# A change to a kernel

A Trainium2 kernel in raw Bass. Each change is traced through the code before it is run; then its result is given, and at the end why.

## The inputs

From the reference program:

~~~python
kernel_name = 'mk_gnn_preln_d2_gnn_r8_5c9940'
~~~

The reference program's inputs, by name, type and shape:

~~~text
x: float32 [6250, 160]
src: int32 [206250]
dst: int32 [206250]
edge_attr_4: float32 [206250, 4]
edge_attr_64: float32 [206250, 64]
node_vec1: float32 [6250, 1]
L0_gnn_lin1_ws: float32 [64, 64]
L0_gnn_lin1_wv: float32 [32, 32]
L0_gnn_fc_w1: float32 [64, 64]
L0_gnn_fc_w2: float32 [64, 224]
L0_gnn_sc_ws: float32 [64, 96]
L0_gnn_sc_wv: float32 [32, 32]
L0_gnn_lin2_ws: float32 [96, 96]
L0_gnn_lin2_wv: float32 [128, 32]
L1_gnn_wm000: float32 [64, 1, 64]
L1_gnn_wm011: float32 [64, 1, 32]
L1_gnn_wm101: float32 [32, 1, 32]
L1_gnn_wm110: float32 [32, 1, 64]
L1_gnn_lm0: float32 [64, 64]
L1_gnn_lm1: float32 [32, 32]
L1_gnn_wu000: float32 [64, 64, 64]
L1_gnn_wu011: float32 [64, 32, 32]
L1_gnn_wu101: float32 [32, 64, 32]
L1_gnn_wu110: float32 [32, 32, 64]
L1_gnn_lu0: float32 [64, 64]
L1_gnn_lu1: float32 [32, 32]
~~~

## The kernel

This version passes the check below. Parts that the changes do not touch are left out, as marked.

~~~python
import concourse.bass as bass
from concourse import mybir
from contextlib import ExitStack
FP32 = mybir.dt.float32
I32 = mybir.dt.int32
BF16 = mybir.dt.bfloat16
ALU = mybir.AluOpType
ACT = mybir.ActivationFunctionType
AX = mybir.AxisListType
P = 128
NODES, EDGES = 6250, 206250
S, V = 64, 32
D = S + 3 * V
TILES = 49
NPAD = P * TILES
ROWS = NPAD + P
# ... lines 17 to 24 left out
GT = 4
WIN = 32
REACH = P // 5
BLOCK = NSUB * P // 2
HT = 2 * GT
RING = 4
HALVES = 202
EIT = HALVES // 2
GROUPS = 2 * HALVES
# ... lines 34 to 46 left out
YROW = 5 * D
EPS = 1e-5
def wait_from(eng, sem, value):
    if not (isinstance(value, int) and value < 1):
        eng.wait_ge(sem, value)
# ... lines 52 to 65 left out
    return bass.AP(tensor=row.tensor, offset=row.offset + start * unit,
                   ap=[lanes, [step * unit, count], [unit, size]])
# ... lines 68 to 73 left out
    mult = lambda o, a, b: nc.vector.tensor_tensor(o, a, b, ALU.mult)
# ... lines 75 to 86 left out
    def sem(name):
        made.append(nc.alloc_semaphore(prefix + name))
        return made[-1]
# ... lines 90 to 94 left out
def store_parts(sp, table, parts, i, rows, stored):
    for c in range(parts):
        sp.dma_start(table[:, bass.ds(2 * i, 2), c, :], rows[V * c:V * c + V, :].rearrange("v (b n) -> v b n", b=2)).then_inc(stored, 16)
# ... lines 98 to 106 left out
def input_nodes(nc, io, scratch, SC, X, BAD, rel, delta, attr, bucket, slot, lane):
    with ExitStack() as ctx:
        sb = lambda n, s, d=FP32: ctx.enter_context(nc.sbuf_tensor(n, s, d))
        sem = phase_sems(nc, ctx)
# ... lines 111 to 114 left out
        a = sb("n1_a", [P, TILES])
# ... lines 116 to 129 left out
        up = sb("w_up", [P, GROUPS])
        good = sb("w_good", [P, 1])
# ... lines 132 to 138 stand in the diff
        src_in, spare_set, split, slots_ready = sem("w_src_in"), sem("w_spare_set"), sem("w_split"), sem("w_slots_ready")
        rel_ready, rrel_ready, delta_ready = sem("w_rel_ready"), sem("w_rrel_ready"), sem("w_delta_ready")
# ... lines 141 to 144 left out
        zeroed, w_zeroed, w_scaled = sem("n1_zeroed"), sem("n1_w_zeroed"), sem("n1_w_scaled")
# ... lines 146 to 148 left out
        h0_ready, h0_out, cleared = sem("n1_h0"), sem("n1_h0_out"), pool_dma_sem(nc, "n1_cleared")
# ... lines 150 to 152 left out
        def _(sp):
# ... lines 154 to 156 left out
            sp.dma_start(base[:, :], io["dst_first"].to_broadcast([P, GROUPS])).then_inc(dst_in, 16)
# ... lines 158 to 166 left out
            sp.dma_start(X[:, NSUB:TILES, :], x[:, NSUB:TILES, :]).then_inc(x_in, 16)
# ... lines 168 to 170 left out
            for a0, a1 in ((0, 96), (96, 101)):
                sp.dma_start(scratch["rel_row"].rearrange("(a b) e -> a (b e)", b=2)[a0:a1, :],
                             rrel[a0:a1, :, :].rearrange("a g e -> a (g e)")).then_inc(rel_out, 16)
            def rows(i):
                sp.wait_ge(h0_ready, i * NSUB + NSUB)
                sp.dma_start(h0_rows[:, bass.ds(i * NSUB, NSUB), :], H0[:, :, :]).then_inc(h0_out, 16)
# ... lines 177 to 181 left out
        def _(pool):
# ... lines 183 to 186 left out
            nc.gpsimd.memset(zero[:, :], 0.0).then_inc(zeroed, 1)
            pool.wait_ge(zeroed, 1)
# ... lines 189 to 191 left out
            for b in range(0, ROWS // P - 4 + 1, 4):
                pool.wait_ge(h_ready, b // 8 + 1)
                pool.dma_start(table[:, b:b + 4, :], zero[:, 0:4 * TROW].rearrange("p (b d) -> p b d", b=4)).then_inc(cleared, 16)
                n += 1
            rest = ROWS // P % 4
            pool.dma_start(table[:, ROWS // P - rest:ROWS // P, :],
                           zero[:, 0:rest * TROW].rearrange("p (b d) -> p b d", b=rest)).then_inc(cleared, 16)
            pool.dma_start(scratch["H0"][NPAD:ROWS, :], zero[:, 0:D]).then_inc(cleared, 16)
            pool.dma_start(scratch["Y"][NPAD:ROWS, :], zero[:, 0:YROW]).then_inc(cleared, 16)
            pool.wait_ge(cleared, 16 * (n + 3))
# ... lines 202 to 243 left out
        def _(dve):
# ... lines 245 to 285 left out
            def window(u):
                if u == 0:
# ... lines 288 to 290 left out
                    nc.vector.tensor_tensor(rel[:, :, :], dst[:, :, :], starts, ALU.subtract).then_inc(rel_ready, 1)
                elif u == 1:
                    nc.vector.tensor_tensor(rrel[:, :, :], rdst[:, :, :], rdst[:, :, 0:1].to_broadcast([101, GT, GT * P]),
                                            ALU.subtract).then_inc(rrel_ready, 1)
                    nc.vector.memset(delta[:, 0:1], 0.0).then_inc(first_set, 1)
                    nc.vector.tensor_tensor(delta[:, 1:GROUPS], base[:, 1:GROUPS], base[:, 0:GROUPS - 1],
                                            ALU.subtract).then_inc(delta_ready, 1)
                elif u == 2:
                    dve.wait_ge(first_set, 1)
                    dve.wait_ge(delta_ready, 1)
                    nc.vector.tensor_scalar(up[:, :], delta[:, :], 0.0, None, ALU.is_ge).then_inc(links, 1)
# ... lines 302 to 304 left out
                    nc.vector.tensor_scalar(low[:, :, :], rel[:, :, :], 0.0, None, ALU.is_ge).then_inc(links, 1)
                elif u == 3:
                    nc.vector.tensor_scalar(high[:, :, :], rel[:, :, :], float(REACH - 1), None, ALU.is_le).then_inc(links, 1)
# ... lines 308 to 351 left out
def messages_by_window(nc, io, scratch, BAD, rel, delta, attr):
    with ExitStack() as ctx:
        sb = lambda n, s, d=FP32: ctx.enter_context(nc.sbuf_tensor(n, s, d))
        sem = phase_sems(nc, ctx)
        pb = lambda n, s: ctx.enter_context(nc.psum_tensor(n, s, FP32))
        src = sb("e1_src", [P, 2, HT], I32)
        bases = sb("e1_bases", [1, GROUPS], I32)
        CY = sb("e1_cy", [P, RING, P])
        cy_lane, cy_col = sb("e1_cy_lane", [P, 1]), sb("e1_cy_col", [P, P])
# ... lines 361 to 367 stand in the diff
        nodes = sb("e1_nodes", [P, WIN])
        fc1 = sb("e1_fc1", [P, P])
        fc2 = sb("e1_fc2", [P, 448])
# ... lines 371 to 376 stand in the diff
        gathered = [pool_dma_sem(nc, f"e1_gathered{k}") for k in range(RING)]
        hid_done, hid_ready, w_done = sem("e1_hid_done"), sem("e1_hid_ready"), sem("e1_w_done")
        eq_ready, st_ready, pr_ready, sum_done = sem("e1_eq"), sem("e1_st"), sem("e1_pr"), sem("e1_sum")
# ... lines 380 to 386 stand in the diff
            with eng.If(eng.value_load(BAD[0:1, 0:1], min_val=0, max_val=EPAD + P * GROUPS) < 1):
                run()
        @blk.sync
        def _(sp):
            def clear(i):
                sp.dma_start(m_parts[bass.ds(i, 1), :, :].rearrange("o p d -> (o p) d"), zero[:, :]).then_inc(cleared, 16)
            def half(i, k):
# ... lines 394 to 396 left out
                sp.dma_start(src[:, k, :], io["src_col"][bass.ds(h, 1), :, :].rearrange("h p t -> (h p) t")).then_inc(src_in[k], 16)
                wait_from(sp, hid_done, h - 1)
                sp.dma_start(es[:, k, :], io["es"][bass.ds(h, 1), :, :].rearrange("h p t -> (h p) t")).then_inc(es_in[k], 16)
            def run():
                sp.wait_ge(zeroed, 1)
                sp.dma_start(cy_lane[:, :], io["carry_lane"]).then_inc(w_in, 16)
                sp.dma_start(cy_col[:, :], io["carry_col"]).then_inc(w_in, 16)
                sp.wait_ge(w_zeroed, 2)
                sp.dma_start(fc2[0:64, 0:224], io["fc_w2"]).then_inc(w_in, 16)
                sp.dma_start(fc2[64:P, 224:448], io["fc_w2"]).then_inc(w_in, 16)
                sp.dma_start(fc1[0:64, 0:64], io["fc_w1"]).then_inc(w_in, 16)
                sp.dma_start(fc1[64:P, 64:P], io["fc_w1"]).then_inc(w_in, 16)
                def body(i):
                    for k in range(2):
                        half(i, k)
                    if not isinstance(i, int):
                        clear(i - 1)
                iterate(sp, EIT, body)
                sp.wait_ge(cleared, 16 * (EIT - 1))
            fast(sp, run)
        @blk.gpsimd
        def _(pool):
# ... lines 419 to 428 left out
            nc.gpsimd.memset(zero[:, :], 0.0).then_inc(zeroed, 1)
            def run():
                nc.gpsimd.memset(fc1[:, :], 0.0).then_inc(w_zeroed, 1)
                nc.gpsimd.memset(fc2[:, :], 0.0).then_inc(w_zeroed, 1)
                nc.gpsimd.iota(nodes[:, :], [[1, WIN]], base=0, channel_multiplier=0,
                               allow_small_or_imprecise_dtypes=True).then_inc(nodes_set, 1)
                iterate(pool, EIT, lambda i: [gathers(i, k, g) for k in range(2) for g in range(2)])
            fast(pool, run)
        @blk.scalar
        def _(act):
# ... lines 439 to 443 left out
            def window(q, g):
                act.wait_ge(sum_done, q + 1)
                wait_from(act, stored, 16 * (q - 1))
                nc.scalar.activation(W[:, g, :], pS[g][:, :], ACT.Copy).then_inc(window_ready, 1)
            def store(q, g):
# ... lines 449 to 451 left out
                act.dma_start(scratch["T"][bass.ds(start, WIN), :].rearrange("n (c d) -> c n d", c=4), W[:, g, :]).then_inc(stored, 16)
# ... lines 453 to 464 left out
            def run():
                act.dma_start(bases[:, :], io["dst_first"]).then_inc(bases_in, 16)
                act.wait_ge(bases_in, 16)
                iterate(act, EIT, body, 2)
                windows_of(GROUPS - 2)
                window(GROUPS - 1, 1)
                store(GROUPS - 2, 0)
                store(GROUPS - 1, 1)
                act.wait_ge(stored, 16 * GROUPS)
            fast(act, run)
        @blk.tensor
        def _(pe):
# ... lines 477 to 489 left out
            def sums(i, k, g):
                q = 4 * i + 2 * k + g
                if g == 0:
                    pe.wait_ge(st_ready, 2 * i + k + 1)
# ... lines 494 to 504 left out
                else:
                    pe.wait_ge(window_ready, q)
                    nc.tensor.matmul(pS[g][:, :], CY[:, 2 * k + g, :], W[:, 1 - g, :], start=False, stop=True,
                                     skip_group_check=True).then_inc(sum_done, 1)
            def body(i):
                for k in range(2):
                    hidden(i, k)
                    if not (isinstance(i, int) and i + k == 0):
                        groups_of(i if k else i - 1, 1 - k)
            def groups_of(i, k):
                for g in range(2):
                    weights(i, k, g)
                    if not (isinstance(i, int) and i + k + g == 0):
                        sums(i if (k or g) else i - 1, k if g else 1 - k, 1 - g)
            def run():
                pe.wait_ge(w_scaled, 1)
                iterate(pe, EIT, body, 2)
                groups_of(EIT - 1, 1)
                sums(EIT - 1, 1, 1)
            fast(pe, run)
        @blk.vector
        def _(dve):
            def onehots(i, k):
# ... lines 528 to 540 stand in the diff
                dve.wait_ge(gathered[2 * k + g], 16 * GT * (i + 1))
                wait_from(dve, sum_done, 4 * i + 2 * k + g - 1)
                for m in range(2):
                    slot = GT * g + 2 * m
                    dve.wait_ge(w_done, 2 * (4 * i + 2 * k + g) + m + 1)
                    edge_products(nc, PR[:, slot:slot + 2, :], pW[slot // 2][:, :].rearrange("p (t w) -> p t w", t=2),
                                  G[:, 2 * k + g, 2 * m:2 * m + 2, :]).then_inc(pr_ready, 2)
            def run():
# ... lines 549 to 554 stand in the diff
    with ExitStack() as ctx:
        sb = lambda n, s, d=FP32: ctx.enter_context(nc.sbuf_tensor(n, s, d))
        sem = phase_sems(nc, ctx)
# ... lines 558 to 563 left out
        a = sb("n2_a", [P, TILES])
# ... lines 565 to 593 left out
        def run(eng, body):
            for i in range(3):
                body(i, True, i >= 1, i >= 2)
            with eng.Fori(3, NIT) as i:
                body(i, True, True, True)
            body(NIT, False, True, True)
            body(NIT + 1, False, False, True)
        @blk.sync
        def _(sp):
            def tables(i, tiles):
                for u in tiles:
# ... lines 605 to 607 left out
                    sp.dma_start(TT[:, u, :], t_rows[:, bass.ds(i * NSUB + u, 1), :].rearrange("p o d -> p (o d)")).then_inc(t_in[u], 16)
# ... lines 609 to 621 left out
            def rows(i, part):
# ... lines 623 to 628 left out
                sp.dma_start(y_rows[:, bass.ds(i * NSUB + first, end - first), :], YT[:, first:end, :]).then_inc(y_out[part], 16)
# ... lines 630 to 739 left out
        def _(dve):
# ... lines 741 to 753 left out
            def combine(i, u):
# ... lines 755 to 758 left out
                part = lambda c, block: row[:, column(c, block):column(c, block) + V]
                nc.vector.tensor_tensor(AG[:, k, S:96], part(1, W4[0]), part(2, W4[1]), ALU.add).then_inc(dot_ready, 1)
# ... lines 761 to 772 left out
            def norm_step(i, step):
# ... lines 774 to 778 left out
                if step == 0:
# ... lines 780 to 782 left out
                    nc.vector.tensor_tensor(four(sc[:, :, 96:192]), four(sc[:, :, 96:192]),
                                            gate[:, :, S:96].unsqueeze(2).to_broadcast([P, NSUB, 3, V]), ALU.mult).then_inc(chain, 1)
# ... lines 785 to 813 left out
            def scalar_parts(i, u):
# ... lines 815 to 819 left out
                nc.vector.tensor_copy(blocks(YT[:, u, :], S, D + V, 3, V),
                                      pYs[k][:, 128:160].unsqueeze(1).to_broadcast([P, 3, V])).then_inc(y_dve, 1)
# ... lines 822 to 825 left out
def second_by_window(nc, io, scratch, BAD, bucket, slot, lane, PART):
    with ExitStack() as ctx:
        sb = lambda n, s, d=FP32: ctx.enter_context(nc.sbuf_tensor(n, s, d))
# ... lines 829 to 835 stand in the diff
        MS = sb("e2_ms", [P, RING, GT, MW])
        BIN = sb("e2_bin", [P, 2, GT, BUCKETS], BF16)
        HIT = sb("e2_hit", [P, GT, BUCKETS])
        rank = sb("e2_rank_of", [P, GT])
        place = sb("e2_place", [P, GT])
        rows = sb("e2_rows", [P, RING, GT], I32)
# ... lines 842 to 852 left out
        pS = ctx.enter_context(nc.psum_tensor("e2_pS", [P, D], FP32))
# ... lines 854 to 857 left out
        rel_in, attr_in, yw_in = (sems(f"e2_{n}_in", 2) for n in ("rel", "attr", "yw"))
# ... lines 859 to 861 left out
        most_ready, bad_set = sem("e2_most_ready"), sem("e2_bad_set")
        lanes_set, sel_ready, s_done, part_ready = sem("e2_lanes_set"), sem("e2_sel"), sem("e2_s_done"), sem("e2_part")
        m_in = [[sem(f"e2_m_in{k}{b}") for b in range(2)] for k in range(2)]
        runs = scratch["M"][0:BUCKETS * CAPACITY, :].rearrange("(b p q) d -> b p (q d)", p=P, q=RUN)
        sent = [pool_dma_sem(nc, f"e2_sent{k}") for k in range(RING)]
        y_lanes = scratch["Y"].rearrange("n (c d) -> (n c) d", c=5)
        blk = ctx.enter_context(nc.Block())
        def fast(eng, run):
            with eng.If(eng.value_load(BAD[0:1, 0:1], min_val=0, max_val=EPAD + P * GROUPS) < 1):
                run()
        def groups(eng, each, sums=None, load=None):
            def body(i, part, n=None, k=0):
                for j in range(4):
                    q = 4 * i + j
                    first = isinstance(i, int) and i in (0, CUT) and j == 0
                    earlier = None if first and i == 0 else (q - 1, i if j else i - 1, (j - 1) % 4 // 2, (j - 1) % 2, part - first)
                    each((q, i, j // 2, j % 2, part), earlier)
                    if sums and n is not None:
                        sums(n, k, j)
                if load and part and not (isinstance(i, int) and i == EIT - 1):
                    load(i - CUT, 0 if n is None else 1 - k)
            body(0, 0)
            with eng.Fori(1, CUT) as i:
                body(i, 0)
            body(CUT, 1)
            for k in range(2):
                body(CUT + 1 + k, 1, k, k)
            with eng.Fori((CUT + 3) // 2, (EIT - 1) // 2) as m:
                for k in range(2):
                    body(2 * m + k, 1, 2 * m + k - CUT - 1, k)
            body(EIT - 1, 1, EIT - 2 - CUT, 0)
            each(None, (GROUPS - 1, EIT - 1, 1, 1, 1))
        @blk.sync
        def _(sp):
            def half(i, k):
                h = 2 * i + k
                wait_from(sp, m_done, 2 * h - 2)
                for g in range(2):
                    start = sp.value_load(bases[0:1, bass.ds(2 * h + g, 1)], min_val=0, max_val=NPAD)
                    sp.dma_start(YW[:, k, g, :], y_lanes[bass.ds(start * 5, P), :]).then_inc(yw_in[k], 16)
                sp.dma_start(rel[:, k, :, :].rearrange("p g e -> p (g e)"),
                             scratch["rel_row"][bass.ds(h, 1), :].to_broadcast([P, HT * P])).then_inc(rel_in[k], 16)
                for first, count in ((0, 16), (16, REACH - 16)):
                    sp.dma_start(attr[5 * first:5 * (first + count), k, :, :].rearrange("p g e -> p (g e)"),
                                 io["attr_row"][bass.ds(h, 1), :, :].to_broadcast([count, 5, HT * P])).then_inc(attr_in[k], 16)
            def run():
                sp.dma_start(bases[:, :], io["dst_first"]).then_inc(bases_in, 16)
                sp.dma_start(node[:, :], io["node"]).then_inc(c_in, 16)
                sp.dma_start(before_lane[:, :], io["below"]).then_inc(c_in, 16)
                sp.wait_ge(bases_in, 16)
                sp.wait_ge(attr_zeroed, 1)
                iterate(sp, EIT, lambda i: [half(i, k) for k in range(2)])
            fast(sp, run)
        @blk.gpsimd
        def _(pool):
# ... lines 917 to 924 left out
            def run():
                nc.gpsimd.memset(attr[:, :, :, :], 0.0).then_inc(attr_zeroed, 1)
                nc.gpsimd.iota(spare[:, :], [[0, 1]], base=PLACES, channel_multiplier=1,
                               allow_small_or_imprecise_dtypes=True).then_inc(spare_set, 1)
                nc.gpsimd.iota(bins[:, :], [[1, BUCKETS]], base=0, channel_multiplier=0,
                               allow_small_or_imprecise_dtypes=True).then_inc(bins_set, 1)
                nc.gpsimd.iota(lanes[:, :], [[1, HALF]], base=0, channel_multiplier=0,
                               allow_small_or_imprecise_dtypes=True).then_inc(lanes_set, 1)
                groups(pool, lambda now, earlier: scatter(*now[:4]) if now else None)
                for j in range(RING):
                    pool.wait_ge(sent[j], 16 * GT * EIT)
            fast(pool, run)
        @blk.scalar
        def _(act):
            def messages(q, i, k, g):
                j = 2 * k + g
                act.wait_ge(m_done, q + 1)
# ... lines 942 to 951 stand in the diff
                        act.wait_ge(sent[j], 16 * GT * CUT)
                for b in range(2):
                    act.dma_start(MB[:, k, b, :, :].rearrange("p q d -> p (q d)"),
                                  runs[bass.ds(2 * n + b, 1), :, :].rearrange("o p d -> (o p) d")).then_inc(m_in[k][b], 16)
            def attributes(q, i, k, g):
# ... lines 957 to 959 left out
                nc.scalar.activation(pA[g][:, :], attr[:, k, g, :], ACT.Copy).then_inc(a_done, 1)
            def each(now, earlier):
                if now:
                    attributes(*now[:4])
# ... lines 964 to 969 stand in the diff
            def pair(g, half):
                return BIN[:, g, 2 * half:2 * half + 2, :].rearrange("p t b -> p (t b)")
            def ranks(q, g, half):
                if half == 0:
                    pe.wait_ge(bin_ready, q + 1)
                opening = isinstance(q, int) and q in (0, 4 * CUT) and half == 0
                if opening and q:
                    pe.wait_ge(most_ready, 1)
                nc.tensor.matmul(both_tiles, below[:, :], pair(g, half), start=opening, stop=True,
                                 skip_group_check=True)
                nc.tensor.matmul(pR[:, 1, :], ones[:, :], BIN[:, g, 2 * half, :], start=False, stop=True,
                                 skip_group_check=True).then_inc(r_done, 1)
            def totals(q, g, half):
                pe.wait_ge(hit_ready, 2 * q + half + 1)
                nc.tensor.matmul(both_tiles, rest[:, :], pair(g, half), start=False, stop=True, skip_group_check=True)
                nc.tensor.matmul(pR[:, 0, :], ones[:, :], BIN[:, g, 2 * half + 1, :], start=False, stop=True,
                                 skip_group_check=True).then_inc(counted, 1)
# ... lines 987 to 995 left out
            def each(now, earlier):
# ... lines 997 to 1005 left out
            def sums(n, k, j):
# ... lines 1007 to 1009 left out
                wait_from(pe, part_ready, n)
# ... lines 1011 to 1014 left out
                last.then_inc(s_done, 1)
            def run():
                pe.wait_ge(tri_set, 3)
                groups(pe, each, sums)
            fast(pe, run)
        @blk.vector
        def _(dve):
# ... lines 1022 to 1026 left out
            def fullest(part, q):
                dve.wait_ge(counted, 2 * q)
                nc.vector.tensor_reduce(most[:, part:part + 1], pR[0:1, 0, :], AX.X, ALU.max).then_inc(most_ready, 1)
            def selects(n, k, j):
# ... lines 1031 to 1033 left out
                wait_from(dve, s_done, n)
                dve.wait_ge(m_in[k][b], 16 * (n // 2 + 1) if isinstance(n, int) else 8 * (n - k) + 16)
                nc.vector.tensor_tensor(SEL[:, b, :, :], MB[:, k, b, :, D:MW].to_broadcast([P, RUN, HALF]),
                                        lanes[:, :].unsqueeze(1).to_broadcast([P, RUN, HALF]), ALU.is_equal).then_inc(sel_ready, 1)
            def hits(q, g, half):
                if half == 0:
                    dve.wait_ge(bin_ready, q + 1)
                dve.wait_ge(r_done, 2 * q + half + 1)
# ... lines 1042 to 1063 left out
            def each(now, earlier):
# ... lines 1065 to 1075 left out
            def run():
                nc.vector.memset(ones[:, :], 1.0).then_inc(tri_set, 1)
                dve.wait_ge(c_in, 32)
                nc.vector.tensor_copy(below[:, :], before_lane[:, :]).then_inc(tri_set, 1)
                nc.vector.tensor_scalar(rest[:, :], before_lane[:, :], -1.0, 1.0, ALU.mult, ALU.add).then_inc(tri_set, 1)
                dve.wait_ge(spare_set, 1)
                dve.wait_ge(bins_set, 1)
                dve.wait_ge(lanes_set, 1)
                groups(dve, each, selects)
                fullest(1, GROUPS)
                dve.wait_ge(most_ready, 2)
                nc.vector.tensor_reduce(peak[:, :], most[:, :], AX.X, ALU.max).then_inc(most_ready, 1)
                dve.wait_ge(most_ready, 3)
                nc.vector.tensor_scalar(BAD[:, :], peak[:, :], float(CAPACITY), None, ALU.is_gt).then_inc(bad_set, 1)
                dve.wait_ge(bad_set, 1)
            fast(dve, run)
def sums_transposed(nc, io, scratch, PART):
    SLOTS = 3
    with ExitStack() as ctx:
        sb = lambda n, s, d=FP32: ctx.enter_context(nc.sbuf_tensor(n, s, d))
        sem = phase_sems(nc, ctx)
# ... lines 1097 to 1103 left out
        pS = [ctx.enter_context(nc.psum_tensor(f"n3_pS{k}", [P, D], FP32)) for k in range(2)]
# ... lines 1105 to 1107 left out
        oh_ready, s_done, a_ready, turned, at_ready = (
# ... lines 1109 to 1181 left out
def sources_transposed(nc, io, scratch, BAD):
    with ExitStack() as ctx:
        sb = lambda n, s, d=FP32: ctx.enter_context(nc.sbuf_tensor(n, s, d))
        sem = phase_sems(nc, ctx)
# ... lines 1186 to 1197 left out
            def run():
                rows = scratch["R"][0:NPAD, :].rearrange("(t p) d -> p t d", p=P)
                for i in range(NIT):
                    if i:
                        sp.wait_ge(turned, NSUB * i)
                    sp.dma_start(A[:, :, :], rows[:, i * NSUB:i * NSUB + NSUB, :]).then_inc(a_in, 16)
                    sp.wait_ge(at_ready, NSUB * (i + 1))
                    store_parts(sp, scratch["A0"], 2, i, AS[:, :, :].rearrange("p t n -> p (t n)"), at_out)
                    store_parts(sp, scratch["A1"], 3, i, AV[:, :, :].rearrange("p t n -> p (t n)"), at_out)
                sp.wait_ge(at_out, 16 * 5 * NIT)
# ... lines 1208 to 1213 left out
            def run():
                pe.wait_ge(id_ready, 2)
                for n in range(TILES):
                    pe.wait_ge(a_in, 16 * (n // NSUB + 1))
                    if n:
                        pe.wait_ge(at_ready, n)
                    nc.tensor.transpose(pT[0:96, 1, :], A[:, n % NSUB, S:D], ident[:, :])
                    nc.tensor.transpose(pT[0:S, 0, :], A[:, n % NSUB, 0:S], ident[:, :]).then_inc(turned, 1)
            general(pe, run)
        @blk.scalar
        def _(act):
            def run():
                for n in range(TILES):
                    act.wait_ge(turned, n + 1)
                    if n >= NSUB:
                        act.wait_ge(at_out, 16 * 5 * (n // NSUB))
                    nc.scalar.activation(AS[:, n % NSUB, :], pT[0:S, 0, :], ACT.Copy)
                    nc.scalar.activation(AV[:, n % NSUB, :], pT[0:96, 1, :], ACT.Copy).then_inc(at_ready, 1)
            general(act, run)
def update_nodes(nc, io, scratch, RES, out):
    B = BLOCK
    QS = 8
    with ExitStack() as ctx:
        sb = lambda n, s, d=FP32: ctx.enter_context(nc.sbuf_tensor(n, s, d))
        sem = phase_sems(nc, ctx)
        w000, w110 = sb("u_w000", [P, 32, S]), sb("u_w110", [P, QS, S])
        wbc = sb("u_wbc", [P, QS, P])
        l0, l1 = sb("u_l0", [S, S]), sb("u_l1", [P, V])
        fold = sb("u_fold", [P, QS + 1, V])
        both = sb("u_both", [P, S])
        ident = sb("u_ident", [P, 96])
        ND = sb("u_nd", [P, 2, B])
        NV = sb("u_nv", [P, 2, B])
        A0 = sb("u_a0", [P, 2, 2, B])
# ... lines 1248 to 1254 stand in the diff
        OUT = sb("u_out", [P, NSUB, D])
        pb = lambda n, s: ctx.enter_context(nc.psum_tensor(n, s, FP32))
        pU0, pU1 = [pb(f"u_pU0{k}", [P, B]) for k in range(2)], pb("u_pU1", [P, B])
        pB = [pb(f"u_pB{k}", [P, B]) for k in range(2)]
        pC = [pb(f"u_pC{k}", [P, B]) for k in range(2)]
        pO = pb("u_pO", [P, D])
        w_in, w_scaled = sem("u_w_in"), sem("u_w_scaled")
        nd_in = [sem(f"u_nd_in{k}") for k in range(2)]
        rep_in = [sem(f"u_rep_in{k}") for k in range(RING)]
        bc_done, z0_ready, z_ready, z1_ready, used = sem("u_bc"), sem("u_z0"), sem("u_z"), sem("u_z1"), sem("u_used")
# ... lines 1265 to 1268 left out
        def tile_cols(u):
            return slice(u * P, u * P + P)
        @blk.sync
        def _(sp):
            def repeat(name, q, block):
                rows = scratch[name][4 * q:4 * q + 4, block, :, :].rearrange("v b c n -> v (b c n)")
                return rows.unsqueeze(0).to_broadcast([V, 4, rows.shape[1]])
# ... lines 1276 to 1281 left out
            def nodes(i, hb):
                block = bass.ds(2 * i + hb, 1)
                wait_from(sp, used, QS * (2 * i + hb - 1))
# ... lines 1285 to 1287 left out
                sp.dma_start(flat(A1[:, hb, :, :]), quad("A1", block)).then_inc(nd_in[hb], 16)
                sp.dma_start(NV[S:P, hb, :], parts_in_rows("X1", block)[0:2, :, :]).then_inc(nd_in[hb], 16)
                sp.dma_start(NV[V:S, hb, :], parts_in_rows("X1", block)[2:3, :, :]).then_inc(nd_in[hb], 16)
            def body(i, more=True):
                for hb in range(2):
                    block = bass.ds(2 * i + hb, 1)
                    for q in range(QS):
# ... lines 1295 to 1297 left out
                        wait_from(sp, z1_ready, s - 3)
                        sp.dma_start(flat(REP[:, slot, 3:5, :]), repeat("X0", q, block)).then_inc(rep_in[slot], 16)
                        sp.dma_start(flat(REP[:, slot, 0:3, :]), repeat("X1", q, block)).then_inc(rep_in[slot], 16)
                        if q == 3 and (hb == 0 or more):
                            nodes(i + hb, 1 - hb)
            nodes(0, 0)
# ... lines 1304 to 1307 left out
        def rep_loaded(eng, i, hb, q):
            n = QS * hb + q
            eng.wait_ge(rep_in[n % RING], 16 * 2 * (2 * QS // RING * i + n // RING + 1))
        @blk.gpsimd
        def _(pool):
            def body(i):
                for hb in range(2):
                    for q in range(QS):
                        s = 2 * QS * i + QS * hb + q
                        n = QS * hb + q
                        if q == 0:
                            pool.wait_ge(nd_in[hb], 16 * 6 * (i + 1))
# ... lines 1320 to 1326 stand in the diff
            dve.wait_ge(w_in, 16 * 11)
            for ap, by in ((w000, 5120 ** -0.5), (w110, 15360 ** -0.5), (wbc, 1.0 / 64)):
                nc.vector.tensor_scalar(ap[:, :, :], ap[:, :, :], by, None, ALU.mult).then_inc(w_scaled, 1)
# ... lines 1330 to 1332 left out
            def body(i):
                for hb in range(2):
                    for q in range(QS):
                        s = 2 * QS * i + QS * hb + q
                        n = QS * hb + q
                        k, rep = n % 2, REP[:, n % RING, :, :]
# ... lines 1339 to 1342 left out
                        wait_from(dve, z1_ready, s)
                        nc.vector.tensor_tensor(
                            Z0[:, k, :, :].rearrange("p (j v) n -> p j v n", j=2),
                            rep[:, 3:5, :].unsqueeze(2).to_broadcast([P, 2, 2, B]),
                            A0[:, hb, :, :].unsqueeze(1).to_broadcast([P, 2, 2, B]), ALU.mult).then_inc(z0_ready, 1)
                        if 3 <= n < 3 + NSUB and not (isinstance(i, int) and i == 0):
# ... lines 1349 to 1354 left out
            def output(i, u):
# ... lines 1356 to 1359 left out
                nc.vector.tensor_tensor(OUT[:, u, :], pO[:, :],
                                        RES[:, bass.ds(n, 1), :].rearrange("p o d -> p (o d)"), ALU.add).then_inc(out_ready, 1)
# ... lines 1362 to 1365 left out
        def _(act):
            def body(i):
                for hb in range(2):
                    act.wait_ge(used, QS * (2 * i + hb + 1))
                    wait_from(act, o_done, NSUB * i)
                    nc.scalar.activation(U1[:, hb, :], pU1[:, :], ACT.Copy).then_inc(u1_ready, 1)
                    nc.scalar.activation(U0[:, hb, :], pU0[hb][:, :], ACT.Copy).then_inc(u0_ready, 1)
                    if hb == 1 and not (isinstance(i, int) and i == 0):
                        store(i - 1)
            def store(i):
                act.wait_ge(out_ready, NSUB * (i + 1))
                act.dma_start(out_rows[:, bass.ds(i * NSUB, NSUB), :], OUT[:, :, :]).then_inc(out_out, 16)
            act.dma_start(wbc[0:S, :, :].rearrange("p a b -> p (a b)"), io["wu011"]).then_inc(w_in, 16)
            act.dma_start(wbc[S:P, :, :].rearrange("p a b -> p (a b)"), io["wu101"]).then_inc(w_in, 16)
            act.dma_start(w000[:, :, :].rearrange("p a b -> p (a b)"), io["wu000"]).then_inc(w_in, 16)
            act.dma_start(w110[:, :, :].rearrange("p a b -> p (a b)"), io["wu110"]).then_inc(w_in, 16)
# ... lines 1382 to 1391 left out
        def _(pe):
            pe.wait_ge(w_scaled, 6)
            def inner(i, hb, q):
                s = 2 * QS * i + QS * hb + q
                k = (QS * hb + q) % 2
                if q == 0:
                    pe.wait_ge(nd_in[hb], 16 * 6 * (i + 1))
                wait_from(pe, z_ready, s - 1)
                nc.tensor.matmul(pC[k][:, :], wbc[S:P, q, :], ND[S:P, hb, :], start=True, stop=True).then_inc(bc_done, 1)
                nc.tensor.matmul(pB[k][:, :], wbc[0:S, q, :], ND[0:S, hb, :], start=True, stop=True).then_inc(bc_done, 1)
# ... lines 1402 to 1411 stand in the diff
                                            start=(q == 0 and first), stop=(q == QS - 1 and place == 0), skip_group_check=True)
                pe.wait_ge(z0_ready, s + 1)
                if q == 0:
                    wait_from(pe, u0_ready, 2 * i + hb - 1)
# ... lines 1416 to 1423 stand in the diff
                folded(0, 0, 2, True)
                folded(0, 1, 3, True)
# ... lines 1426 to 1429 left out
                if q == QS - 1:
                    nc.tensor.matmul(pU0[hb][0:S, :], l0[:, :], ND[0:S, hb, :], start=False, stop=True, skip_group_check=True)
                    for c in quarter:
                        r = slice(V * c, V * c + V)
                        last = nc.tensor.matmul(pU1[r, :], l1[r, :], NV[r, hb, :], start=False, stop=True, skip_group_check=True)
# ... lines 1435 to 1462 left out
def general_edges(nc, io, scratch, BAD, second):
# ... lines 1464 to 1467 left out
    with ExitStack() as ctx:
        sb = lambda n, s, d=FP32: ctx.enter_context(nc.sbuf_tensor(f"{tag}_{n}", s, d))
        sem = phase_sems(nc, ctx, tag + "_")
        frm = sb("from", [P, HT], I32)
        zero = sb("zero", [P, 10 * D])
        zeroed, cleared = sem("zeroed"), sem("cleared")
# ... lines 1474 to 1488 left out
        pS = ctx.enter_context(nc.psum_tensor(f"{tag}_pS", [P, 2, 512], FP32))
# ... lines 1490 to 1492 left out
        gathered, same_ready, msg_ready, f_done, s_done = (
            pool_dma_sem(nc, f"{tag}_gathered"), sem("same_ready"), sem("msg_ready"), sem("f_done"), sem("s_done"))
# ... lines 1495 to 1501 left out
        def _(sp):
            def half(h):
# ... lines 1504 to 1513 left out
            def run():
                if second:
                    sp.wait_ge(zeroed, 1)
                    for k in range(5):
                        sp.dma_start(table.rearrange("(b p q) d -> b p (q d)", b=5, p=P)[k:k + 1, :, :].rearrange("o p d -> (o p) d"),
                                     zero[:, :]).then_inc(cleared, 16)
                    sp.wait_ge(cleared, 16 * 5)
                sp.dma_start(mark[:, :], io["mark"]).then_inc(c_in, 16)
                sp.dma_start(limit[:, :], io["limit"]).then_inc(c_in, 16)
                sp.dma_start(fc2[0:64, :], io["fc_w2"]).then_inc(c_in, 16)
                sp.dma_start(fc2[64:P, :], io["fc_w2"]).then_inc(c_in, 16)
                sp.wait_ge(w_zeroed, 1)
                sp.dma_start(fc1[0:64, 0:64], io["fc_w1"]).then_inc(c_in, 16)
                sp.dma_start(fc1[64:P, 64:P], io["fc_w1"]).then_inc(c_in, 16)
                iterate(sp, HALVES, half)
            general(sp, run)
        @blk.gpsimd
        def _(pool):
            def half(h):
# ... lines 1533 to 1543 left out
            def run():
                nc.gpsimd.memset(fc1[:, :], 0.0).then_inc(w_zeroed, 1)
                nc.gpsimd.memset(zero[:, :], 0.0).then_inc(zeroed, 1)
                nc.gpsimd.iota(spare[:, :], [[0, 1]], base=NPAD, channel_multiplier=1,
                               allow_small_or_imprecise_dtypes=True).then_inc(spare_set, 1)
                if second:
                    pool.wait_ge(cleared, 16 * 5)
                iterate(pool, HALVES, half)
                pool.wait_ge(added, 16 * HT * HALVES)
            general(pool, run)
        @blk.scalar
        def _(act):
            def half(h):
# ... lines 1557 to 1569 left out
        def _(pe):
            def half(h):
                if not second:
                    pe.wait_ge(half_in, 16 * loads * (h + 1))
                    wait_from(pe, sum_ready, HT * h)
                    nc.tensor.matmul(pH[:, :], fc1[:, :], es[:, :], start=True, stop=True).then_inc(hid_done, 1)
                    pe.wait_ge(hid_ready, h + 1)
                for t in range(HT):
# ... lines 1578 to 1588 left out
                    if second:
                        nc.tensor.matmul(pS[:, 0, 0:D], SAME[:, :], MSG[:, 0:D], start=True, stop=True).then_inc(s_done, 1)
                    else:
# ... lines 1592 to 1594 left out
                        last.then_inc(s_done, 1)
            def run():
                pe.wait_ge(w_scaled, 1)
                iterate(pe, HALVES, half)
            general(pe, run)
        @blk.vector
        def _(dve):
            def half(h):
                dve.wait_ge(half_in, 16 * loads * (h + 1))
                for t in range(HT):
# ... lines 1605 to 1612 left out
                    wait_from(dve, s_done, n)
# ... lines 1614 to 1626 left out
                    else:
                        dve.wait_ge(w_done, n + 1)
                        edge_products(nc, MSG[:, :].unsqueeze(1), pW[:, :].unsqueeze(1), G[:, 0:D].unsqueeze(1)).then_inc(msg_ready, 1)
# ... lines 1630 to 1636 left out
            def run():
                dve.wait_ge(c_in, 16 * 6)
                dve.wait_ge(spare_set, 1)
                nc.vector.tensor_scalar(fc2[:, :], fc2[:, :], 0.125, None, ALU.mult).then_inc(w_scaled, 1)
                iterate(dve, HALVES, half)
            general(dve, run)
def build(nc, io, out):
    scratch = {
        "H0": nc.dram_tensor("h0_table", [ROWS, D], FP32),
        "Y": nc.dram_tensor("y_table", [ROWS, YROW], FP32),
# ... lines 1647 to 1653 stand in the diff
    scratch = {k: v.ap() for k, v in scratch.items()}
    with ExitStack() as keep, ExitStack() as until_middle:
        RES = keep.enter_context(nc.sbuf_tensor("residual_kept", [P, TILES, D], FP32))
        BAD = keep.enter_context(nc.sbuf_tensor("bad_kept", [1, 1], I32))
        bucket, slot, lane = (keep.enter_context(nc.sbuf_tensor(f"{n}_kept", [P, GROUPS * GT], FP32)) for n in ("bucket", "slot", "lane"))
        SC = until_middle.enter_context(nc.sbuf_tensor("sc_kept", [P, TILES, 192], FP32))
        with ExitStack() as until_windows:
            rel = until_windows.enter_context(nc.sbuf_tensor("rel_kept", [P, GROUPS, GT], FP32))
            delta = until_windows.enter_context(nc.sbuf_tensor("delta_kept", [P, GROUPS], FP32))
            attr = until_windows.enter_context(nc.sbuf_tensor("attr_kept", [P, GROUPS * GT, 4], FP32))
            input_nodes(nc, io, scratch, SC, RES, BAD, rel, delta, attr, bucket, slot, lane)
            messages_by_window(nc, io, scratch, BAD, rel[:, :, :].rearrange("p g t -> p (g t)"), delta, attr)
# ... lines 1666 to 1668 left out
        with ExitStack() as until_sums:
            PART = until_sums.enter_context(nc.sbuf_tensor("part_kept", [P, TILES, D], FP32))
            second_by_window(nc, io, scratch, BAD, bucket, slot, lane, PART)
            sums_transposed(nc, io, scratch, PART)
# ... lines 1673 to 1741 left out
~~~

## The check

Each version is built for the chip and then run in the instruction-level simulator with its race detector on. The run must end, and the outputs must be finite and agree with the reference within bounds. A version can fail by a data race, a semaphore race, a deadlock, NaN or inf, wrong values, a read of memory that it has not written, or a refusal by the build. The simulator fills memory that was never written with NaN and refuses most reads of bytes that still belong to an earlier tile. The race detector takes semaphore waits and drains, with what follows from them, as order. Queue order serves between TensorE's matmuls and transposes, except in the row-tile case below; on another engine it does not order a compute instruction's write after an earlier compute instruction's read, whatever the distance. It also counts as data races, when nothing orders them, two engines on one PSUM bank and 32-partition quadrant, reads included; two matmuls from different row tiles of one tiling mode into one bank and quadrant; and two Pool instructions in which different Q7 cores both read or both write the same 16 partitions, the cores being counted from each operand's start partition. A wait on an engine's compute instruction covers its earlier compute instructions. Most reads of SBUF or PSUM bytes last written under another tensor's name are refused, padding included.

## Change 1, to the kernel above

~~~diff
--- before.py
+++ after.py
@@ -132,7 +132,7 @@
         rising = sb("w_rising", [P, 1])
         ones = sb("w_ones", [P, P])
         rdst = sb("w_rdst", [101, GT, GT * P], I32)
-        rrel = sb("w_rrel", [101, GT, GT * P])
+        rrel = sb("w_rrel", [101, GT, GT * P], BF16)
         pB = ctx.enter_context(nc.psum_tensor("w_pB", [P, 1], FP32))
         dst_in, rel_out, attr_in = sem("w_dst_in"), sem("w_rel_out"), sem("w_attr_in")
         links, first_set = sem("w_links"), sem("w_first_set")
@@ -361,7 +361,6 @@
         es = sb("e1_es", [P, 2, GT * P])
         hid = sb("e1_hid", [P, 2, GT * P])
         G = sb("e1_g", [P, RING, GT, D])
-        EQ = sb("e1_eq", [P, 2, HT, WIN])
         ST = sb("e1_st", [P, 2, HT, 4, WIN])
         PR = sb("e1_pr", [P, HT, PRODUCTS])
         W = sb("e1_w", [P, 2, ATTR])
@@ -371,6 +370,9 @@
         pH = pb("e1_pH", [P, GT * P])
         pW = [pb(f"e1_pW{k}", [P, 448]) for k in range(GT)]
         pS = [pb(f"e1_pS{k}", [P, ATTR]) for k in range(2)]
+        pK = pb("e1_pK", [P, HT * WIN + WIN + P])
+        EQ = pK[:, 0:HT * WIN].rearrange("p (t w) -> p t w", w=WIN)
+        p_nodes, p_col = pK[:, HT * WIN:HT * WIN + WIN], pK[:, HT * WIN + WIN:]
         w_in, w_zeroed, w_scaled, nodes_set = sem("e1_w_in"), sem("e1_w_zeroed"), sem("e1_w_scaled"), sem("e1_nodes_set")
         src_in = [sem(f"e1_src_in{k}") for k in range(2)]
         es_in = [sem(f"e1_es_in{k}") for k in range(2)]
@@ -380,7 +382,7 @@
         window_ready, stored, turns, bases_in = (
             sem("e1_window"), sem("e1_stored"), sem("e1_turns"), sem("e1_bases_in"))
         zero = sb("e1_zero", [P, PARTS * RUN * MW])
-        zeroed, cleared = sem("e1_zeroed"), sem("e1_cleared")
+        zeroed, cleared, kept = sem("e1_zeroed"), sem("e1_cleared"), sem("e1_kept")
         m_parts = scratch["M"][0:PLACES, :].rearrange("(b p q) d -> b p (q d)", p=P, q=PARTS * RUN)
         blk = ctx.enter_context(nc.Block())
         def fast(eng, run):
@@ -528,13 +530,14 @@
                 h = 2 * i + k
                 wait_from(dve, sum_done, 2 * h - 2)
                 for g in range(2):
-                    nc.vector.tensor_scalar(CY[:, 2 * k + g, :], cy_col[:, :], delta[:, bass.ds(2 * h + g, 1)], cy_lane[:, :],
+                    nc.vector.tensor_scalar(CY[:, 2 * k + g, :], p_col, delta[:, bass.ds(2 * h + g, 1)], cy_lane[:, :],
                                             ALU.add, ALU.is_equal)
-                nc.vector.tensor_tensor(EQ[:, k, :, :], nodes[:, :].unsqueeze(1).to_broadcast([P, HT, WIN]),
+                wait_from(dve, st_ready, h)
+                nc.vector.tensor_tensor(EQ, p_nodes.unsqueeze(1).to_broadcast([P, HT, WIN]),
                                         rel[:, bass.ds(HT * h, HT)].unsqueeze(2).to_broadcast([P, HT, WIN]),
                                         ALU.is_equal).then_inc(eq_ready, 1)
                 dve.wait_ge(eq_ready, h + 1)
-                nc.vector.tensor_tensor(ST[:, k, :, :, :], EQ[:, k, :, :].unsqueeze(2).to_broadcast([P, HT, 4, WIN]),
+                nc.vector.tensor_tensor(ST[:, k, :, :, :], EQ.unsqueeze(2).to_broadcast([P, HT, 4, WIN]),
                                         attr[:, bass.ds(HT * h, HT), :].unsqueeze(3).to_broadcast([P, HT, 4, WIN]),
                                         ALU.mult).then_inc(st_ready, 1)
             def products(i, k, g):
@@ -549,6 +552,9 @@
                 dve.wait_ge(w_in, 96)
                 nc.vector.tensor_scalar(fc2[:, :], fc2[:, :], 0.125, None, ALU.mult).then_inc(w_scaled, 1)
                 dve.wait_ge(nodes_set, 1)
+                nc.vector.tensor_copy(p_nodes, nodes[:, :]).then_inc(kept, 1)
+                nc.vector.tensor_copy(p_col, cy_col[:, :]).then_inc(kept, 1)
+                dve.wait_ge(kept, 2)
                 iterate(dve, EIT, lambda i: [(onehots(i, k), products(i, k, 0), products(i, k, 1)) for k in range(2)])
             fast(dve, run)
 def middle_nodes(nc, io, scratch, SC, RES):
@@ -829,7 +835,7 @@
         sem = phase_sems(nc, ctx)
         sems = lambda n, c: [sem(f"{n}{k}") for k in range(c)]
         bases = sb("e2_bases", [1, GROUPS], I32)
-        rel = sb("e2_rel", [P, 2, 2, GT * P])
+        rel = sb("e2_rel", [P, 2, 2, GT * P], BF16)
         attr = sb("e2_attr", [P, 2, 2, GT * P])
         YW = sb("e2_yw", [P, 2, 2, D])
         OH = sb("e2_oh", [P, 2, GT * P])
@@ -942,10 +948,12 @@
                 wait_from(act, sent[j], 16 * GT * i)
                 nc.scalar.activation(MS[:, j, :, 0:D].rearrange("p (b t) d -> p b t d", b=2), pairs(pM[g], D), ACT.Copy)
                 nc.scalar.activation(MS[:, j, :, D:MW], lane[:, bass.ds(GT * q, GT)].unsqueeze(2), ACT.Copy).then_inc(ms_ready, 1)
+            def taken_out(n):
+                act.wait_ge(s_done, n + 1)
+                nc.scalar.activation(PART[:, bass.ds(n, 1), :].rearrange("p o d -> p (o d)"), pS[:, :], ACT.Copy).then_inc(part_ready, 1)
             def part(n, k, j):
-                if j == 3:
-                    act.wait_ge(s_done, n + 1)
-                    nc.scalar.activation(PART[:, bass.ds(n, 1), :].rearrange("p o d -> p (o d)"), pS[:, :], ACT.Copy).then_inc(part_ready, 1)
+                if j == 1 and not (isinstance(n, int) and n == 0):
+                    taken_out(n - 1)
             def load(n, k):
                 if isinstance(n, int) and n == 0:
                     for j in range(RING):
@@ -964,6 +972,7 @@
                 if earlier:
                     messages(*earlier[:4])
             fast(act, lambda: groups(act, each, part, load))
+            fast(act, lambda: taken_out(TILES - 1))
         @blk.tensor
         def _(pe):
             both_tiles = pR[:, :, :].rearrange("p t b -> p (t b)")
@@ -1248,7 +1257,7 @@
         A1 = sb("u_a1", [P, 2, 3, B])
         REP = sb("u_rep", [P, RING, 5, B])
         Z0 = sb("u_z0", [P, 2, 4, B])
-        Z1 = sb("u_z1", [P, 2, 3, B])
+        Z1 = sb("u_z1", [P, 4, 3, B])
         ZC = sb("u_zc", [P, 2, 2, 3, B])
         U0 = sb("u_u0", [P, 2, B])
         U1 = sb("u_u1", [P, 2, B])
@@ -1320,7 +1329,7 @@
                         rep_loaded(pool, i, hb, q)
                         wait_from(pool, used, s - 1)
                         pool.wait_ge(z0_ready, s + 1)
-                        nc.gpsimd.tensor_tensor(Z1[:, n % 2, :, :], REP[:, n % RING, 0:3, :], A1[:, hb, :, :], ALU.mult).then_inc(z1_ready, 1)
+                        nc.gpsimd.tensor_tensor(Z1[:, n % 4, :, :], REP[:, n % RING, 0:3, :], A1[:, hb, :, :], ALU.mult).then_inc(z1_ready, 1)
             iterate(pool, NIT, body)
         @blk.vector
         def _(dve):
@@ -1402,10 +1411,11 @@
             def outer(i, hb, q):
                 s = 2 * QS * i + QS * hb + q
                 k = (QS * hb + q) % 2
-                def summed(m):
-                    half = slice(S * (m % 2), S * (m % 2) + S)
-                    w, z = (w000[:, 4 * q + m, :], Z0[:, k, m, :]) if m < 4 else (w110[:, q, :], Z1[:, k, m - 4, :])
-                    nc.tensor.matmul(pU0[hb][half, :], w, z, start=(q == 0 and m < 2), stop=(q == QS - 1 and m == 5), skip_group_check=True)
+                def summed(m, q=q, side=None):
+                    side = m % 2 if side is None else side
+                    half = slice(S * side, S * side + S)
+                    w, z = (w000[:, 4 * q + m, :], Z0[:, k, m, :]) if m < 4 else (w110[:, q, :], Z1[:, q % 4, m - 4, :])
+                    nc.tensor.matmul(pU0[hb][half, :], w, z, start=(q == 0 and m < 2), stop=(q == QS - 1 and m == 6), skip_group_check=True)
                 def folded(m, c, place, first):
                     r = slice(V * place, V * place + V)
                     return nc.tensor.matmul(pU1[r, :], fold[:, q if m else QS, :], ZC[:, k, m, c, :],
@@ -1416,8 +1426,11 @@
                 for m in range(4):
                     summed(m)
                 pe.wait_ge(z1_ready, s + 1)
-                for m in range(4, 7):
+                for m in range(4, 6):
                     summed(m)
+                if q % 2:
+                    summed(6, q - 1, 0)
+                    summed(6, q, 1)
                 pe.wait_ge(z_ready, s + 1)
                 if q == 0:
                     wait_from(pe, u1_ready, 2 * i + hb)
@@ -1647,7 +1660,7 @@
         "T": nc.dram_tensor("t_table", [ROWS, TROW], FP32),
         **{name: nc.dram_tensor(name.lower() + "_table", [V, 2 * NIT, parts, BLOCK], FP32)
            for name, parts in (("X0", 2), ("X1", 3), ("A0", 2), ("A1", 3))},
-        "rel_row": nc.dram_tensor("rel_row", [HALVES, HT * P], FP32),
+        "rel_row": nc.dram_tensor("rel_row", [HALVES, HT * P], BF16),
         "R": nc.dram_tensor("r_table", [ROWS, D], FP32),
         "M": nc.dram_tensor("m_table", [PLACES + P, MW], FP32),
     }
~~~

### Trace

1. The diff, hunk by hunk.
 - `rrel` (node phase) becomes BF16 and keeps its shape [101, 4, 512].
 - e1: the SBUF tensor `EQ` goes. PSUM tensor `pK` comes in, with `EQ`, `p_nodes` and `p_col` as its columns.
 - e1: semaphore `kept` is added.
 - e1 `onehots`: it reads `p_col` and `p_nodes`, has one `EQ` slot, and waits on `st_ready`.
 - e1 DVE `run`: two copies into `pK` and a wait.
 - e2: `rel` becomes BF16.
 - e2 ACT: `taken_out(n-1)` runs at j == 1 instead of tile n at j == 3.
 - e2 ACT: a second `fast(act, ...)` performs `taken_out(TILES - 1)`.
 - Update: `Z1` goes from 2 to 4 slots, and Pool writes `n % 4`.
 - Update: `summed` gains `q` and `side`, and m = 6 is issued in pairs on odd q.
 - DRAM `rel_row` becomes BF16.

2. BF16 `rrel`, `rel_row`, `rel`. DVE converts int32 differences to bf16 on write. Both DMAs then have bf16 on each side, so the sync queue does no cast. Integers up to 256 are exact in bf16. The fast path uses differences up to `REACH - 1`, which is 24, and a larger value cannot round down that far. The lines that consume e2 `rel` are left out; a bf16 input against fp32 is legal for VectorE.

3. Space and legality of `pK`. Its width is 256 + 32 + 128 = 416 fp32, or 1664 bytes, which is one bank. The banks are pH 1, pW 4, pS 2, pK 1: eight in all, which fits exactly if each tensor takes one bank, and pW's 1792-byte outputs need that. The Trainium skill allows VectorE one PSUM tensor input per instruction. CY reads `p_col` with SBUF scalars, EQ reads `p_nodes` with SBUF `rel`, and ST reads EQ with SBUF `attr`. Each has one, and writes are 4-byte. Only DVE touches this bank in the printed lines.

4. Can EQ be overwritten while ST of the previous half still reads it? At h = 0 the wait is skipped. At h = 1, `wait_from(dve, st_ready, h)` needs one ST finished; at h = 201 it needs 201. Each ST increments by 1, so every earlier reader is done. The following `eq_ready` wait of h + 1 orders the read after the write.

5. First reads of `p_nodes` and `p_col`. The six weight DMAs give `w_in` 96, and `cy_col` is one of them; `nodes_set` precedes the copy of `nodes`. Then `dve.wait_ge(kept, 2)` precedes `iterate`. This closes.

6. Could the delayed evacuation deadlock in e2? PE `sums` holds `wait_from(pe, part_ready, n)` before writing `pS` for tile n. ACT supplies count n at j == 1 of tile n, after `taken_out(n-1)` sees s_done >= n. Some lines of `sums` are left out. Its `last.then_inc(s_done, 1)` stands at function level while ACT counts one per tile, so it runs at one j. DVE makes the two `SEL` halves in separate j calls, which points to a j of at least 1. Of PE, ACT's work at j == 1 needs only `each` work and the sums of tile n-1, which PE issues before that, so no cycle appears in the printed lines.

7. Did the old j == 3 wait protect `MB` in `load`? At the end of tile n, `load(n+1, 1-k)` refills the slot of tile n-1. Formerly s_done >= n+1 stood before it; now s_done >= n does. Tile n-1's sums are finished at s_done = n, and its selects before that. For n = 0 slot 1 is fresh; for n = 1 slot 0 was used by tile 0 and s_done >= 1 covers it; n = 47 loads 48 after s_done >= 47. The reuse remains ordered. PART indices run 0 to 47 in the loop and 48 at the end.

8. The second `fast(act, ...)`. What does it read? `fast` expands to `eng.If(eng.value_load(BAD[0:1, 0:1], ...) < 1)`, so ACT loads `BAD` from SBUF a second time, after all of `groups`. In the same block DVE ends its `run` with `nc.vector.tensor_scalar(BAD[:, :], peak[:, :], float(CAPACITY), None, ALU.is_gt).then_inc(bad_set, 1)`. Is this write before or after the new load?

9. Order write then read would need ACT to wait on something following the write. The only increment is `bad_set`, and the printed wait on it is DVE's own. ACT's last visible waits are `m_done` for q = 403, `sent`, and `s_done`; `sent` is Pool's scatter count and `s_done` is PE's. DVE feeds those through its selects and hits, all before the `BAD` write. None of them follows it.

10. Order read then write would need DVE to wait on ACT work after the load. What follows the load on ACT is `taken_out(48)`, whose `part_ready` has no printed DVE wait. Before the write DVE waits on `counted` = 808, then `most_ready` 2 and 3, which PE and DVE supply. PE's count does not depend on ACT's later load. So neither direction is ordered. In the former code ACT's only `BAD` load was at the start, before the attribute and message work that PE and DVE progress rests on. The Trainium skill calls the engines independent processors that meet only through semaphores. The value would likely be 0 either way, so the outcome of the branch does not matter, but the access pair does.

11. Update phase, space. With NSUB = 7 (NIT = 7 over 49 tiles) B is 448, so `Z1` becomes 4*3*448*4 = 21504 bytes, a growth of 10752. The listed tensors come to 146432 bytes, and the kept `RES` 31360 plus bucket, slot and lane 19392 give 197184, below about 208 KiB.

12. `Z1` reuse. Pool at step s writes slot s % 4, last holding s-4, whose m = 6 plane is read by PE at s-4 or s-3. `wait_from(pool, used, s - 1)` requires outer s-2 complete. At s = 4 that is used >= 3, covering outer 2, beyond the needed outer 1. Slots agree, as QS = 8 makes q % 4 equal n % 4.

13. Flags and terms. At q = 1, `summed(6, 0, 0)` uses `w110[:, 0]` and slot 0, and `summed(6, 1, 1)` slot 1; every m = 6 term is added once. The starts at m = 0, 1 of q = 0 are unchanged per half. At q = 7 side 0 gets no stop from `summed`, but the following `l0` matmul has `stop=True`. The sum over halves does not depend on which half took the term.

14. Weighing. The buffers, slots and banks hold in the printed lines. The one fault found is the second `BAD` load on ACT, unordered against DVE's final `BAD` write in the same block. It exists on every schedule because no semaphore path joins them, so the forecast is a data race. The residual doubt is whether a left-out ACT wait orders the pair, or whether the detector skips register loads.

Verdict before the run: it fails with a data race (chance of passing: 10 in 100).

### Result

The version failed with a data race.

~~~text
RaceCondition: Single-core race (core 0)
WRITE(bad_kept) without proper synchronization with prior op READ(bad_kept) which is Activation_sequencer instruction #8836, but this WRITE is only synchronized with Activation_sequencer instructions through #8828.
Prior Instruction I-6551 : ACT TensorLoad out=[R[Activation_tmp_load_bad_kept_6550]] in=[dt.int32@bad_kept_set:[[1, 1], [1, 1]]] 
Current Instruction I-8460 : DVE TensorScalarPtr wait:S[e2_most_ready]>=3 out=[dt.int32@bad_kept_set:[[1, 1], [1, 1]]] in=[dt.float32@e2_peak_set:[[1, 1], [1, 1]], 1280] op0=AluOpType.is_gt reverse0=False op1=AluOpType.bypass reverse1=False apply_transpose=False is_tensor_scalar_addr=False is_scalar_tensor_tensor=False is_tensor_tensor_scan=False negate_second_output=False  update:S[e2_bad_set]++1
~~~

## Trying a fix

Steps 8 to 10 found this fault: the READ(bad_kept), Activation_sequencer #8836, is the second `fast` load, and the DVE `is_gt` WRITE(bad_kept), I-8460, covers that sequencer only through #8828. The last evacuation belongs under the first branch, which needs no second load.

~~~diff
--- before.py
+++ after.py
@@ -972,6 +972,5 @@
                 if earlier:
                     messages(*earlier[:4])
-            fast(act, lambda: groups(act, each, part, load))
-            fast(act, lambda: taken_out(TILES - 1))
+            fast(act, lambda: (groups(act, each, part, load), taken_out(TILES - 1)))
         @blk.tensor
         def _(pe):
~~~

ACT again loads `BAD` once, before the work on which the DVE write depends, while `taken_out(48)` still follows `groups` and waits for `s_done` 49. No wait or buffer changes, so no deadlock is added. The remaining risk is a second fault in the update phase, which may not have run; its `Z1` slots, space and matmul flags hold on recount. Chance of passing: 88 in 100.

The patched version passed the check.

The pass confirms that the pair is gone and that no second fault shows in the update phase; nothing was run on a chip. The patch cures the fault: one load now governs `groups` and `taken_out(TILES - 1)`. It adds no wait and gives up no part of the change. By the printed lines a DVE wait for `part_ready` at `TILES` before the `BAD` write would also order the pair, as that count comes after the second load; this was not run. No hunk was tested alone.

## Why change 1 failed

A write after a read on another engine needs a semaphore path, by the check's own rule; the Trainium skill's overview likewise has engines meet only through semaphores. Before the change ACT's one load preceded the work on which DVE's write rests.

On a chip (not run) the order would be open: a write above `CAPACITY` landing first would skip the last copy into `PART`; with `BAD` zero either order gives the same branch.

The trace in hindsight. The forecast was right, and by the real cause: steps 8 to 10 decided it. Step 14's doubt that "the detector skips register loads" is settled by the message, which names the TensorLoad, and so is its doubt about a left-out ACT wait, since the load stands as the prior operation. The sums recount: `pK` 416 columns, 1664 bytes; `Z1` 21504 bytes at an NSUB of 7; `RES` 31360, the three kept tensors 19392, the listed tensors 146432. Step 6 could only infer where `last.then_inc(s_done, 1)` falls, step 2 left `rel`'s consumers open, step 11's NSUB rests on a left-out line, and step 12's count of one `used` per step rests on increments that are not printed. The patched version passed with the buffers, slots, banks and waits of steps 2 to 7 and 11 to 13 unchanged, so none of them hid a second fault that the check finds.

To carry over. When a change adds a load of a branch flag from SBUF, for instance by a second call of a helper, check which other engine writes that flag and whether semaphore waits order the new load with that write.
